# A change to a kernel

A Trainium2 kernel in Tile. Each change is traced through the code before it is run; then its result is given, and at the end why.

## The inputs

From the reference program:

~~~python
kernel_name = 'mk_recurrent_d1_jaxref_r4_53a5fc'
~~~

The reference program's inputs, by name, type and shape:

~~~text
L0_attn_x: float32 [1, 2048, 512]
L0_attn_Wq: float32 [512, 2048]
L0_attn_Wk: float32 [512, 2048]
L0_attn_Wv: float32 [512, 2048]
L0_attn_Wz: float32 [512, 2048]
L0_attn_Wa: float32 [512, 16]
L0_attn_Wb: float32 [512, 16]
L0_attn_conv_q_w: float32 [2048, 4]
L0_attn_conv_k_w: float32 [2048, 4]
L0_attn_conv_v_w: float32 [2048, 4]
L0_attn_norm_w: float32 [2048]
L0_attn_Wout: float32 [2048, 512]
L0_ffn_up_weight: float32 [2048, 512]
L0_ffn_down_weight: float32 [512, 2048]
L0_ffn_up_scale: float32 [2048]
L0_ffn_down_scale: float32 [512]
L0_ffn_output_scale: float32 [1]
~~~

## The kernel

This version passes the check below.

~~~python
from contextlib import ExitStack
import numpy as np
import concourse.bass as bass
import concourse.tile as tile
from concourse import mybir
from concourse._compat import with_exitstack
from concourse.masks import make_identity
F32 = mybir.dt.float32
F32R = mybir.dt.float32r
AF = mybir.ActivationFunctionType
ALU = mybir.AluOpType
PSUM = bass.MemoryType.PSUM
P = 128
S = 2048
HID = 512
H = 16
D = 128
LAGS = 4
HALO = LAGS - 1
CH = H * D
KC = HID // P
NP = H // 2
TB = 512
NTB = S // TB
TC = TB // P
NT = S // P
LW = P // LAGS
FF = 2048
NFC = FF // P
ROPE_BASE = 1000000.0
EPS_LN = 1e-5
EPS_RMS = 1e-6
NORM_MIN = 1e-12
class InOrder:
    def __init__(self, tc, engine):
        self.tc, self.engine = tc, engine
    def __getattr__(self, op):
        def run(*args, **kwargs):
            return self.tc.keep_in_program_order(getattr(self.engine, op)(*args, **kwargs))
        return run
@with_exitstack
def recurrent_layer(ctx: ExitStack, tc: tile.TileContext, a: dict, out: bass.AP):
    nc = tc.nc
    pe, dve = InOrder(tc, nc.tensor), InOrder(tc, nc.vector)
    pool = InOrder(tc, nc.gpsimd)
    loads = {"by": nc.sync}
    const = ctx.enter_context(tc.tile_pool(name="const", bufs=1))
    xnT = const.tile([P, KC, HALO + S], F32, name="xnT")
    ss_acc = const.tile([P, NT], F32, name="ss_acc")
    ident = const.tile([P, P], F32, name="ident")
    of_head = const.tile([P, NP, LW], F32, name="of_head")
    turns = const.tile([P, 4], F32, name="turns")
    w_ab = const.tile([P, KC, LW], F32, name="w_ab")
    no_ab = const.tile([LW, HALO], F32, name="no_ab")
    of_heads = const.tile([P, NP // 2, LW], F32, name="of_heads")
    ones = const.tile([P, LW], F32, name="ones")
    eps_ln = const.tile([P, 1], F32, name="eps_ln")
    eps_rms = const.tile([P, 1], F32, name="eps_rms")
    conv_w = const.tile([P, 3, NP, 2, LAGS], F32, name="conv_w")
    norm_w = const.tile([P, NP, 2], F32, name="norm_w")
    up_scale = const.tile([P, NFC], F32, name="up_scale")
    kept = {n: const.tile([P, NP, 2, HALO], F32, name=f"kept_{n}") for n in ("rq", "rk", "rv", "k", "v")}
    kept_r = const.tile([LW, HALO], F32, name="kept_r")
    dram = ctx.enter_context(tc.tile_pool(name="dram", bufs=1, space=bass.MemoryType.DRAM))
    s_dram = dram.tile([S, HID], F32, name="s_dram")
    ln_dram = [dram.tile([2, TB], F32, name=f"ln_dram{b}") for b in range(NTB)]
    ab_dram = dram.tile([LW, HALO + S], F32, name="ab_dram")
    ss_dram = dram.tile([NTB, TB], F32, name="ss_dram")
    signs_dram = {n: dram.tile([P, NFC, HID], F32R, name=f"{n}_signs") for n in ("up", "down")}
    f_dram = dram.tile([TB, HID], F32, name="f_dram")
    co_dram = [dram.tile([LAGS, LW, TB], F32, name=f"co_dram{b}") for b in range(NTB)]
    att = ctx.enter_context(ExitStack())
    mm = att.enter_context(tc.tile_pool(name="mm", bufs=6, space=PSUM))
    sums = att.enter_context(tc.tile_pool(name="sums", bufs=1, space=PSUM))
    qk = att.enter_context(ExitStack())
    qks = qk.enter_context(tc.tile_pool(name="qks", bufs=1))
    make_identity(nc, ident)
    nc.vector.memset(ones, 1.0)
    nc.vector.memset(eps_ln, EPS_LN)
    nc.vector.memset(eps_rms, EPS_RMS)
    nc.vector.memset(xnT[:, :, 0:HALO], 0.0)
    for n in kept:
        nc.gpsimd.memset(kept[n], 0.0)
    nc.gpsimd.memset(kept_r, 0.0)
    nc.gpsimd.memset(no_ab, 0.0)
    def small_loads():
        nc.sync.dma_start(conv_w, a["conv_w"])
        nc.sync.dma_start(w_ab, a["w_ab"])
        nc.sync.dma_start(ab_dram[:, 0:HALO], no_ab)
        nc.sync.dma_start(turns, a["turns"])
        nc.sync.dma_start(of_head, a["of_head"])
        nc.sync.dma_start(of_heads, a["of_heads"])
        nc.sync.dma_start(norm_w, a["norm_w"])
        nc.sync.dma_start(up_scale, a["up_scale"])
    gates = {}
    def first_layer_norm():
        mv = qks.tile([P, TC, 2], F32, tag="mv", name="mv0", bufs=2)
        rstd = qks.tile([P, TC], F32, tag="rstd", name="rstd0", bufs=2)
        x_in = qks.tile([P, TC, HID], F32, tag="pr", name="x_in0", bufs=2)
        def normalise(c):
            one = slice(c, c + 1)
            nc.scalar.activation(rstd[:, one], mv[:, one, 1], AF.Sqrt, bias=eps_ln)
            dve.reciprocal(rstd[:, one], rstd[:, one])
            dve.tensor_scalar(
                x_in[:, c, :], x_in[:, c, :], mv[:, c, 0:1], rstd[:, one], ALU.subtract, ALU.mult
            )
        for c in range(TC):
            nc.sync.dma_start(x_in[:, c, :], a["x"][c * P : (c + 1) * P, :])
            st = qks.tile([P, 6], F32, tag="st", name=f"st{c}", bufs=2)
            dve.bn_stats(st, x_in[:, c, :])
            dve.bn_aggr(mv[:, c, :], st)
            if c:
                normalise(c - 1)
        normalise(TC - 1)
        return x_in
    def transpose(x_in, idle_work):
        for c in range(TC):
            tp = mm.tile([P, KC, P], F32, tag="mm", name=f"tp{c}")
            for k in range(KC):
                pe.transpose(tp[:, k, :], x_in[:, c, k * P : (k + 1) * P], ident)
            idle_work(TB // 2)
            nc.scalar.copy(xnT[:, :, HALO + c * P : HALO + (c + 1) * P], tp)
    means = {}
    def statistics(b, c):
        if c == 0:
            means[b] = qks.tile([P, TC, 2], F32, tag="mv", name=f"mv{b}", bufs=2)
            nc.sync.dma_start(xnT[:, :, HALO + b * TB : HALO + (b + 1) * TB], a["xT"][b])
        t = b * TC + c
        x_in = qks.tile([P, HID], F32, tag="x_in", name=f"x_in{t}", bufs=1)
        nc.sync.dma_start(x_in, a["x"][t * P : (t + 1) * P, :])
        st = qks.tile([P, 6], F32, tag="st", name=f"st{t}", bufs=2)
        dve.bn_stats(st, x_in)
        dve.bn_aggr(means[b][:, c, :], st)
    def centre(b):
        mv = means.pop(b)
        ln = qks.tile([P, 2, TC], F32, tag="ln", name=f"ln{b}", bufs=2)
        nc.scalar.mul(ln[:, 0, :], mv[:, :, 0], -1.0)
        nc.scalar.activation(ln[:, 1, :], mv[:, :, 1], AF.Sqrt, bias=eps_ln)
        dve.reciprocal(ln[:, 1, :], ln[:, 1, :])
        for i in range(2):
            nc.sync.dma_start(ln_dram[b][i].rearrange("(c p) -> p c", p=P), ln[:, i, :])
        less = ln_dram[b][0:1].partition_broadcast(P)
        for k in range(KC):
            nc.gpsimd.dma_start(
                xnT[:, k : k + 1, HALO + b * TB : HALO + (b + 1) * TB], less, accum_op=ALU.add
            )
    def divide(b):
        rstd = qks.tile([P, TB], F32, tag="rq", name=f"rstd{b}", bufs=1)
        nc.sync.dma_start(rstd, ln_dram[b][1].partition_broadcast(P))
        at = xnT[:, :, HALO + b * TB : HALO + (b + 1) * TB]
        dve.tensor_tensor(at, at, rstd.unsqueeze(1).to_broadcast([P, KC, TB]), ALU.mult)
    def gate_products(b):
        chunks = mm.tile([P, TB], F32, tag="mm", name=f"ab{b}")
        for k in range(KC):
            pe.matmul(
                chunks[LW * k : LW * k + LW, :],
                w_ab[:, k, :],
                xnT[:, k, HALO + b * TB : HALO + (b + 1) * TB],
                start=True,
                stop=True,
                tile_position=(0, LW * k),
            )
        ab = qks.tile([P, TB], F32, tag="rk", name=f"ab_sb{b}", bufs=1)
        nc.scalar.copy(ab, chunks)
        to = ab_dram[:, HALO + b * TB : HALO + (b + 1) * TB]
        nc.gpsimd.dma_start(to, ab[0:LW, :])
        for k in range(1, KC):
            nc.gpsimd.dma_start(to, ab[LW * k : LW * k + LW, :], accum_op=ALU.add)
    def gate(b):
        g = qks.tile([P, TB], F32, tag="gate", name=f"gate{b}", bufs=1)
        other = qks.tile([P, TB], F32, tag="rk", name=f"gate_b{b}", bufs=1)
        for r in range(0, P, H):
            lo = HALO + b * TB - r // LW
            nc.sync.dma_start(g[r : r + H, :], ab_dram[0:H, lo : lo + TB])
            nc.sync.dma_start(other[r : r + H, :], ab_dram[H:, HALO + b * TB : HALO + (b + 1) * TB])
        dve.tensor_tensor(g, g, other, ALU.mult)
        nc.scalar.activation(g, g, AF.Sigmoid)
        gates[b] = g
    weights = {}
    def load(pool, n, p, b):
        w = pool.tile([P, KC, 2 * P], F32, tag="w", name=f"w{n}{p}_{b}", bufs=3)
        loads["by"].dma_start(w, a[f"w{n}"][p])
        weights[n] = w
    def with_halo(pool, name, tag, bufs, p, b):
        t = pool.tile([P, 2, HALO + TB], F32, tag=tag, name=f"{name}_{p}_{b}", bufs=bufs)
        nc.scalar.copy(t[:, :, 0:HALO], kept[name][:, p])
        return t
    def keep_halo(name, t, p, b):
        if b < NTB - 1:
            nc.scalar.copy(kept[name][:, p], t[:, :, TB : TB + HALO])
    def project(n, p, b, to):
        for j in range(2):
            pp = mm.tile([P, TB], F32, tag="mm", name=f"p{n}{j}_{p}_{b}")
            for k in range(KC):
                pe.matmul(
                    pp,
                    weights[n][:, k, j * P : (j + 1) * P],
                    xnT[:, k, HALO + b * TB : HALO + (b + 1) * TB],
                    start=(k == 0),
                    stop=(k == KC - 1),
                )
            nc.scalar.activation(to[:, j, :], pp, AF.Silu)
    def raw_of(pool, n, p, b, bufs=2):
        raw = with_halo(pool, f"r{n}", "raw", bufs, p, b)
        project(n, p, b, raw[:, :, HALO:])
        keep_halo(f"r{n}", raw, p, b)
        return raw
    def convolve(i, p, raw, to):
        for j in range(2):
            nc.scalar.mul(to[:, j, :], raw[:, j, HALO:], conv_w[:, i, p, j, LAGS - 1 : LAGS])
            for w in range(LAGS - 2, -1, -1):
                dve.scalar_tensor_tensor(
                    to[:, j, :],
                    raw[:, j, w : w + TB],
                    conv_w[:, i, p, j, w : w + 1],
                    to[:, j, :],
                    ALU.mult,
                    ALU.add,
                )
    banks = {}
    dots_due = []
    squares_due = []
    outputs_due = []
    def queries(p, b):
        load(qks, "q", p, b)
        q = qks.tile([P, LAGS, 2, TB], F32, tag="q", name=f"q_{p}_{b}", bufs=1)
        q0 = q[:, LAGS - 1]
        convolve(0, p, raw_of(qks, "q", p, b), q0)
        return q
    def turn(q):
        q0, q1 = q[:, LAGS - 1], q[:, LAGS - 2]
        nc.scalar.mul(q1, q0, turns[:, 0:1])
        for j in range(2):
            dve.scalar_tensor_tensor(
                q1[:, j, :], q0[:, 1 - j, :], turns[:, 2 - j : 3 - j], q1[:, j, :], ALU.mult, ALU.add
            )
        for s in range(2, LAGS):
            at = LAGS - 1 - s
            dve.scalar_tensor_tensor(
                q[:, at], q[:, at + 1], turns[:, 3:4], q[:, at + 2], ALU.mult, ALU.subtract
            )
    def products(p, b, q, between=None, beside_k=None):
        n = f"_{p}_{b}"
        load(qks, "k", p, b)
        q0 = q[:, LAGS - 1]
        k = with_halo(qks, "k", "k", 1, p, b)
        raw = raw_of(qks, "k", p, b)
        if p % 2 == 0:
            sum_squares()
        convolve(1, p, raw, k[:, :, HALO:])
        keep_halo("k", k, p, b)
        if between:
            between()
        turn(q)
        if beside_k:
            beside_k()
        sq = [qks.tile([P, 2, TB], F32, tag=f"sq{j}", name=f"sq{j}" + n, bufs=2 - j) for j in range(2)]
        for j in range(2):
            nc.scalar.activation(sq[j][:, 0], q0[:, j], AF.Square)
            nc.scalar.activation(sq[j][:, 1], k[:, j, HALO:], AF.Square)
        nc.gpsimd.dma_start(sq[0], sq[1], accum_op=ALU.add)
        squares_due.append((p, sq[0]))
        def product(to, j, lo, hi):
            k0 = k[:, j, lo : lo + TB]
            k_lags = bass.AP(k0.tensor, k0.offset, [k0.ap[0], [1, hi - lo], k0.ap[1]])
            dve.tensor_tensor(to, q[:, lo:hi, j, :], k_lags, ALU.mult)
        pr = qks.tile([P, LAGS, TB], F32, tag="pr", name="pr0" + n, bufs=2)
        product(pr, 0, 0, LAGS)
        if not b or p % 2 == 0:
            pr1 = qks.tile([P, LAGS, TB], F32, tag="pr", name="pr1" + n, bufs=2)
            product(pr1, 1, 0, LAGS)
            if b:
                nc.gpsimd.dma_start(pr, pr1, accum_op=ALU.add)
            elif p < NP - 1:
                dve.tensor_tensor(pr, pr, pr1, ALU.add)
        else:
            for lo in range(0, LAGS, 2):
                half = qks.tile([P, 2, TB], F32, tag="half", name=f"half{lo}" + n, bufs=1)
                product(half, 1, lo, lo + 2)
                dve.tensor_tensor(pr[:, lo : lo + 2], pr[:, lo : lo + 2], half, ALU.add)
        if not b:
            prs = [pr, pr1] if p == NP - 1 else [pr]
            dots_due.append([p, prs, of_head[:, p], p == NP - 1, True])
            return
        for h in range(0, P, D // 2):
            first, second = slice(h, h + D // 4), slice(h + D // 4, h + D // 2)
            if p % 2 == 0:
                nc.gpsimd.dma_start(pr[first], pr[second], accum_op=ALU.add)
            else:
                both = dots_due[-1][1][0]
                nc.gpsimd.dma_start(both[second], pr[first])
                nc.gpsimd.dma_start(both[second], pr[second], accum_op=ALU.add)
        if p % 2 == 0:
            dots_due.append([p, [pr], of_heads[:, p // 2], p == NP - 2, False])
        else:
            dots_due[-1][-1] = True
    def add(to, s, heads, src, start, stop):
        rows = to[LW * s : LW * s + LW, :]
        pe.matmul(rows, heads, src, start=start, stop=stop, tile_position=(0, LW * s))
    def sum_squares():
        if not squares_due:
            return
        if squares_due[0][0] == 0:
            banks["squares"] = sums.tile([P, TB], F32, tag="squares", name="squares")
        for p, sq in squares_due:
            for i in (1, 0):
                add(banks["squares"], 2 * (p % 2) + 1 - i, of_head[:, p], sq[:, i, :], p < 2, p >= NP - 2)
        squares_due.clear()
    def sum_dots():
        p, prs, heads, last, _ = dots_due.pop(0)
        if p == 0:
            banks["dots"] = sums.tile([P, TB], F32, tag="dots", name="dots")
        for pr in prs:
            for s in range(LAGS):
                src = pr[:, LAGS - 1 - s, :]
                add(banks["dots"], s, heads, src, p == 0, last and pr is prs[-1])
    def sums_of_o(b):
        so = mm.tile([P, TB], F32, tag="mm", name=f"so{b}")
        for j in range(2):
            add(so, j, ones, squares[b][:, j], True, True)
        row = vs.tile([P, HID], F32, tag="part", name=f"so_sb{b}", bufs=3)
        nc.scalar.copy(row[0 : 2 * LW], so[0 : 2 * LW])
        nc.gpsimd.dma_start(ss_dram[b : b + 1], row[0:1])
        nc.gpsimd.dma_start(ss_dram[b : b + 1], row[LW : LW + 1], accum_op=ALU.add)
    squares = {}
    rows = {}
    def norms(b):
        sqs = banks["squares"]
        r = qks.tile([P, HALO + TB], F32, tag="r", name=f"r{b}", bufs=1)[0 : 2 * LW]
        nc.scalar.copy(r[0:LW, 0:HALO], kept_r)
        sq2 = qks.tile([P, TB], F32, tag="rk", name=f"sq2{b}", bufs=1)[0 : 2 * LW]
        nc.scalar.copy(sq2, sqs[2 * LW :, :])
        norm = r[:, HALO:]
        dve.tensor_tensor(norm, sq2, sqs[0 : 2 * LW, :], ALU.add)
        dve.tensor_scalar_max(norm, norm, NORM_MIN * NORM_MIN)
        nc.scalar.activation(norm, norm, AF.Sqrt)
        rows[b] = r
    def norms_in_rows(b):
        r = rows[b]
        dve.reciprocal(r[:, HALO:], r[:, HALO:])
        if b < NTB - 1:
            nc.scalar.copy(kept_r, r[0:LW, TB : TB + HALO])
        rk = qks.tile([P, TB], F32, tag="rk", name=f"rk{b}", bufs=1)
        rq = qks.tile([P, TB], F32, tag="rq", name=f"rq{b}", bufs=1)
        for s in range(LAGS):
            at = slice(LW * s, LW * s + LW)
            nc.sync.dma_start(rq[at, :], r[LW :, HALO:])
            nc.sync.dma_start(rk[at, :], r[0:LW, HALO - s : HALO - s + TB])
        rows[b] = rk, rq
    def coefficients(b):
        dots = banks["dots"]
        rk, rq = rows.pop(b)
        dve.tensor_tensor(rq, rq, gates.pop(b), ALU.mult)
        dve.scalar_tensor_tensor(rk, dots, 1.0 / D**0.5, rk, ALU.mult, ALU.mult)
        dve.tensor_tensor(rk, rk, rq, ALU.mult)
        nc.sync.dma_start(co_dram[b].rearrange("s r t -> (s r) t"), rk)
    gated = {}
    def values(p, b, raw):
        v = with_halo(vs, "v", "v", 1, p, b)
        convolve(2, p, raw, v[:, :, HALO:])
        keep_halo("v", v, p, b)
        return v
    def load_wo(p, b):
        wo = vs.tile([P, 2, HID], F32, tag="wo", name=f"wo_{p}_{b}", bufs=3)
        loads["by"].dma_start(wo, a["wo"][p])
        return wo
    def gates_of_output(p, b):
        z = vs.tile([P, 2, TB], F32, tag="z", name=f"z_{p}_{b}", bufs=1)
        project("z", p, b, z)
        return z
    def weighted(p, b, v):
        n = f"_{p}_{b}"
        o = vs.tile([P, 2, TB], F32, tag="o", name="o" + n, bufs=1)
        for s in range(LAGS):
            if s % 2 == 0:
                bc = vs.tile([P, 2, TB], F32, tag="bc", name=f"bc{s}" + n, bufs=3)
                for h in range(2):
                    row = co_dram[b][s : s + 2, 2 * p + h, :]
                    loads["by"].dma_start(
                        bc[h * D // 2 : (h + 1) * D // 2], row.partition_broadcast(D // 2)
                    )
            b2 = bc[:, s % 2].unsqueeze(1).to_broadcast([P, 2, TB])
            v_s = v[:, :, HALO - s : HALO - s + TB]
            if s == 0:
                dve.tensor_tensor(o, v_s, b2, ALU.mult)
            else:
                te = vs.tile([P, 2, TB], F32, tag="te", name=f"te{s}" + n, bufs=2)
                dve.tensor_tensor(te, v_s, b2, ALU.mult)
                dve.tensor_tensor(o, o, te, ALU.add)
        if p == 0:
            squares[b] = vs.tile([P, 2, TB], F32, tag="ss", name=f"ss{b}", bufs=1)
            nc.scalar.activation(squares[b], o, AF.Square)
        else:
            o2 = vs.tile([P, 2, TB], F32, tag="o2", name="o2" + n, bufs=1)
            nc.scalar.activation(o2, o, AF.Square)
            pool.dma_start(squares[b], o2, accum_op=ALU.add)
        return o
    def gated_output(p, b, o, z, wo):
        oz = vs.tile([P, 2, TB], F32, tag="oz", name=f"oz_{p}_{b}", bufs=3)
        for j in range(2):
            dve.scalar_tensor_tensor(
                oz[:, j, :], o[:, j, :], norm_w[:, p, j : j + 1], z[:, j, :], ALU.mult, ALU.mult
            )
        gated[p] = oz, wo
        if p % 2 == 1:
            pairs = gated.pop(p - 1), gated.pop(p)
            outputs_due.append(lambda midway: output_projection(p, b, midway, *pairs))
        if p == NP - 1:
            outputs_due.append(lambda midway: sums_of_o(b))
    def output_projection(p, b, midway, *pairs):
        for c in range(TC):
            if midway and c == TC // 2:
                midway()
            po = mm.tile([P, HID], F32, tag="mm", name=f"po{c}_{p}_{b}")
            for i, (of, w) in enumerate(pairs):
                for j in range(2):
                    pe.matmul(
                        po,
                        of[:, j, c * P : (c + 1) * P],
                        w[:, j, :],
                        start=(i == 0 and j == 0),
                        stop=(i == 1 and j == 1),
                    )
            part = vs.tile([P, HID], F32, tag="part", name=f"part{c}_{p}_{b}", bufs=3)
            nc.scalar.copy(part, po)
            t = b * TC + c
            rows = s_dram[t * P : (t + 1) * P, :]
            if p == 1:
                nc.gpsimd.dma_start(rows, part)
            else:
                nc.gpsimd.dma_start(rows, part, accum_op=ALU.add)
    def output_projections(midway=None):
        if midway and not outputs_due:
            midway()
        while outputs_due:
            outputs_due.pop(0)(midway)
            midway = None
    first_due = []
    def step(p, b, beside_q=None, beside_k=None):
        at = b >= 0
        change = p == 0 and at
        q = queries(p, b + 1)
        if beside_q:
            beside_q()
        if change and b:
            sum_squares()
            norms(b)
        due = bool(dots_due) and dots_due[0][-1]
        if change and not b:
            def beside_k():
                norms(b)
                norms_in_rows(b)
        products(p, b + 1, q, (lambda: norms_in_rows(b)) if change and b else None, beside_k)
        if p == NP - 1 and b + 2 < NTB:
            gate_products(b + 2)
        if at:
            load(vs, "v", p, b)
            raw = raw_of(vs, "v", p, b, 1)
        if first_due:
            first_due.pop()()
        if at:
            v = values(p, b, raw)
        output_projections(sum_dots if due else None)
        if change:
            coefficients(b)
        if at:
            load(vs, "z", p, b)
            wo = load_wo(p, b)
            z = gates_of_output(p, b)
            out_of = lambda: gated_output(p, b, weighted(p, b, v), z, wo)
            if change:
                first_due.append(out_of)
            else:
                out_of()
        if p == 1 and at:
            gate(b + 1)
        if b + 2 < NTB:
            if p < TC:
                statistics(b + 2, p)
            if p == TC - 1:
                centre(b + 2)
            elif p == 5:
                divide(b + 2)
    still = qks.tile([P, 2, HALO + TB], F32, tag="raw", name="still", bufs=2)
    nc.vector.memset(still[:, 0, :], 0.0)
    unread = mm.tile([P, TB], F32, tag="mm", name="unread")
    def idle_work(n):
        pe.matmul(unread[:, 0:n], still[:, 0, 0:P], still[:, 0, 0:n], start=True, stop=True)
    for n in (TB, TB, TB // 2):
        idle_work(n)
    x_in = first_layer_norm()
    small_loads()
    transpose(x_in, idle_work)
    def in_two_terms(pool, x, tag, bufs, shape, name):
        hi = pool.tile(shape, F32R, tag=f"{tag}_hi", name=f"{name}_hi", bufs=bufs)
        lo = pool.tile(shape, F32R, tag=f"{tag}_lo", name=f"{name}_lo", bufs=bufs)
        dve.tensor_copy(hi, x)
        dve.tensor_tensor(lo, x, hi, ALU.subtract)
        return hi, lo
    def tokens(b):
        return xnT[:, :, HALO + b * TB : HALO + (b + 1) * TB]
    def up_projection(ph, pool, f, b, up_f, xs):
        for k in range(KC):
            for i, term in enumerate(xs):
                pe.matmul(
                    ph,
                    up_f[:, k, :],
                    term[:, k, :],
                    start=(k == 0 and i == 0),
                    stop=(k == KC - 1 and i == 1),
                )
        hid = pool.tile([P, TB], F32, tag="hid", name=f"hid{f}_{b}", bufs=3)
        nc.scalar.activation(hid, ph, AF.Relu, scale=up_scale[:, f : f + 1])
        return in_two_terms(pool, hid, "hid", 5, [P, TB], f"hid{f}_{b}")
    G = 4
    with tc.tile_pool(name="pre", bufs=1, side="right") as pre:
        signs = {}
        def fetch(g, which):
            for f in range(G * g, G * g + G):
                raw = pre.tile([P, HID], F32, tag="raw", name=f"pre_{which}_raw{f}", bufs=4)
                src = a[which][f]
                nc.sync.dma_start(raw, src.rearrange("p k m -> p (k m)") if which == "up" else src)
                sign = pre.tile([P, HID], F32R, tag="sign", name=f"pre_{which}{f}", bufs=8)
                nc.scalar.activation(sign, raw, AF.Sign)
                nc.gpsimd.dma_start(signs_dram[which][:, f], sign)
                signs[which, f] = sign
        hids = {}
        def ups(lo, hi):
            for f in range(lo, hi):
                up_f = signs.pop(("up", f)).rearrange("p (k m) -> p k m", k=KC)
                ph = mm.tile([P, TB], F32, tag="mm", name=f"ph{f}")
                hids[f] = up_projection(ph, pre, f, 0, up_f, xs)
        def downs(g, lo, hi):
            for c in range(lo, hi):
                pf = mm.tile([P, HID], F32, tag="mm", name=f"pf{g}_{c}")
                for f in range(G * g, G * g + G):
                    for i, term in enumerate(hids[f]):
                        pe.matmul(
                            pf,
                            term[:, c * P : (c + 1) * P],
                            signs["down", f],
                            start=(f == G * g and i == 0),
                            stop=(f == G * g + G - 1 and i == 1),
                        )
                part = pre.tile([P, HID], F32, tag="part", name=f"f{g}_{c}", bufs=3)
                nc.scalar.copy(part, pf)
                to = f_dram[c * P : (c + 1) * P, :]
                if g == 0:
                    nc.gpsimd.dma_start(to, part)
                else:
                    nc.gpsimd.dma_start(to, part, accum_op=ALU.add)
        xs = in_two_terms(pre, tokens(0), "xs", 1, [P, KC, TB], "xs0")
        for p in range(NP):
            g = p // 2
            if p == 0:
                def first_ups():
                    fetch(0, "up")
                    ups(0, G)
                step(p, -1, None, first_ups)
            elif p % 2 == 0:
                step(p, -1, lambda: ups(G * g, G * g + 2), lambda: ups(G * g + 2, G * g + G))
            else:
                step(p, -1, lambda: downs(g, 0, 2), lambda: downs(g, 2, TC))
            if p < NP - 1:
                fetch((p + 1) // 2, "down" if p % 2 == 0 else "up")
            if p == 0:
                gate_products(0)
            elif p == 2:
                gate(0)
    vs = att.enter_context(tc.tile_pool(name="vs", bufs=1, side="right"))
    for b in range(NTB - 1):
        for p in range(NP):
            step(p, b)
    last = NTB - 1
    loads["by"] = InOrder(tc, nc.sync)
    load(vs, "v", 0, last)
    raw = raw_of(vs, "v", 0, last, 1)
    load(vs, "v", 1, last)
    load(vs, "z", 0, last)
    sum_squares()
    norms(last)
    norms_in_rows(last)
    v = values(0, last, raw)
    raw = raw_of(vs, "v", 1, last, 1)
    load(vs, "v", 2, last)
    wo = load_wo(0, last)
    sum_dots()
    coefficients(last)
    output_projections()
    qk.close()
    ffw = ctx.enter_context(tc.tile_pool(name="ffw", bufs=1))
    up = ffw.tile([P, NFC, HID], F32R, name="up")
    NFD = 4
    first_down = ffw.tile([P, NFD, HID], F32R, name="first_down")
    down_scale = ffw.tile([P, HID], F32, name="down_scale")
    out_scale = ffw.tile([P, 1], F32, name="out_scale")
    rms = ffw.tile([P, NT], F32, name="rms")
    def ups_ahead(f, ph):
        hids.append((1, f, up_projection(ph, ffw, f, 1, up_of(f), xs)))
    def up_of(f):
        return up[:, f].rearrange("p (k m) -> p k m", k=KC)
    v_weights = {}
    for p in range(NP + 1):
        if 1 < p < NP:
            weights["v"] = v_weights.pop(p)
            raw = raw_of(vs, "v", p, last, 1)
        if p:
            z = gates_of_output(p - 1, last)
        if p % 2 == 1:
            output_projections()
        if 0 < p < NP:
            load(vs, "z", p, last)
            v = values(p, last, raw)
        if p and p + 2 < NP:
            load(vs, "v", p + 2, last)
        if p + 2 < NP:
            v_weights[p + 2] = weights["v"]
        if p:
            gated_output(p - 1, last, o, z, wo)
        if p < NP:
            o = weighted(p, last, v)
        if 0 < p < NP:
            wo = load_wo(p, last)
        if p < NP:
            some = slice(2 * p, 2 * p + 2)
            pool.dma_start(up[:, some], signs_dram["up"][:, some])
        else:
            pool.dma_start(first_down, signs_dram["down"][:, 0:NFD])
        if p == 4:
            xs = in_two_terms(ffw, tokens(1), "xs", 1, [P, KC, TB], "xs1")
    hids = []
    for f in range(2):
        ups_ahead(f, mm.tile([P, TB], F32, tag="mm", name=f"ph{f}_1"))
    output_projections()
    nc.sync.dma_start(down_scale, a["down_scale"].partition_broadcast(P))
    nc.sync.dma_start(out_scale, a["out_scale"].partition_broadcast(P))
    nc.sync.dma_start(ss_acc, ss_dram.rearrange("b (c p) -> p (b c)", p=P))
    nc.scalar.activation(rms, ss_acc, AF.Sqrt, bias=eps_rms, scale=1.0 / CH)
    dve.reciprocal(rms, rms)
    att.close()
    with tc.tile_pool(name="ff", bufs=1, side="right") as ff, tc.tile_pool(
        name="ph", bufs=3, space=PSUM
    ) as phs, tc.tile_pool(name="pf", bufs=1, space=PSUM) as pfs:
        down = ff.tile([P, NFC - NFD, HID], F32R, name="down")
        for f in range(NFD, NFC, G):
            nc.gpsimd.dma_start(down[:, f - NFD : f - NFD + G], signs_dram["down"][:, f : f + G])
        def ends(b, banks=None):
            loaded = []
            for c in range(TC):
                t = b * TC + c
                rows = slice(t * P, (t + 1) * P)
                x = ff.tile([P, HID], F32, tag="x", name=f"x{t}", bufs=4)
                nc.sync.dma_start(x, a["x"][rows, :])
                y = ff.tile([P, HID], F32, tag="y", name=f"y{t}", bufs=4)
                nc.sync.dma_start(y, s_dram[rows, :])
                g = ff.tile([P, HID], F32, tag="g", name=f"g{t}", bufs=4)
                if not banks:
                    nc.sync.dma_start(g, f_dram[rows, :])
                loaded.append((rows, x, y, g))
            def scale(c):
                g = loaded[c][-1]
                dve.scalar_tensor_tensor(
                    g, banks[c] if banks else g, out_scale, down_scale, ALU.mult, ALU.mult
                )
            def gate(c):
                rows, x, y, g = loaded[c]
                t = b * TC + c
                nc.scalar.activation(g, g, AF.Silu)
                dve.scalar_tensor_tensor(g, y, rms[:, t : t + 1], g, ALU.mult, ALU.mult)
                dve.tensor_tensor(g, g, x, ALU.add)
                nc.sync.dma_start(out[rows, :], g)
            return scale, gate
        def down_projection(c, f, terms):
            for i, term in enumerate(terms):
                pe.matmul(
                    pf[c],
                    term[:, c * P : (c + 1) * P],
                    first_down[:, f] if f < NFD else down[:, f - NFD],
                    start=(f == 0 and i == 0),
                    stop=(f == NFC - 1 and i == 1),
                )
        for b in range(1, NTB):
            pf = [pfs.tile([P, HID], F32, name=f"pf{c}") for c in range(TC)]
            for f in range(2, NFC + 2):
                ub, uf = (b, f) if f < NFC else (b + 1, f - NFC)
                if uf == 0 and ub < NTB:
                    xs = ahead
                if ub < NTB:
                    ph = phs.tile([P, TB], F32, name="ph")
                    hids.append((ub, uf, up_projection(ph, ffw, uf, ub, up_of(uf), xs)))
                if b == 1 and f == 2:
                    scale, gate = ends(0)
                if b == 1 and f in (6, 8, 10, 12):
                    scale(f // 2 - 3)
                    gate(f // 2 - 3)
                if b > 1 and f < 2 + TC:
                    gate(f - 2)
                if f == NFC - 4 and b + 1 < NTB:
                    ahead = in_two_terms(
                        ff if b == 1 else ffw, tokens(b + 1), "xs", 1, [P, KC, TB], f"xs{b + 1}"
                    )
                if b == last and f >= NFC - 3:
                    continue
                _, df, terms = hids.pop(0)
                for c in range(TC):
                    down_projection(c, df, terms)
            scale, gate = ends(b, pf)
            if b == last:
                for cs in (0, 1), (2,), (3,):
                    for _, df, terms in hids:
                        for c in cs:
                            down_projection(c, df, terms)
                    for c in cs:
                        scale(c)
                        if c:
                            gate(c - 1)
                gate(TC - 1)
            else:
                for c in range(TC):
                    scale(c)
def _by_pairs(w):
    w = w.reshape(*w.shape[:-1], NP, 2, 2, D // 2)
    return np.swapaxes(w, -2, -3).reshape(*w.shape[:-4], NP, 2, P)
def _laid_out(i):
    a = {"x": i["L0_attn_x"].reshape(S, HID)}
    a["xT"] = a["x"].reshape(NTB, TB, KC, P).transpose(0, 3, 2, 1)
    for n in "qkvz":
        w = _by_pairs(i[f"L0_attn_W{n}"].reshape(KC, P, CH))
        a[f"w{n}"] = w.transpose(2, 1, 0, 3, 4).reshape(NP, P, KC, 2 * P)
    a["wo"] = _by_pairs(i["L0_attn_Wout"].T).transpose(1, 3, 2, 0)
    w_ab = np.concatenate([i[f"L0_attn_W{n}"] for n in "ab"], axis=1)
    a["w_ab"] = w_ab.reshape(KC, P, LW).transpose(1, 0, 2)
    conv = [_by_pairs(i[f"L0_attn_conv_{n}_w"].T) for n in "qkv"]
    a["conv_w"] = np.stack(conv).transpose(4, 0, 2, 3, 1)
    a["norm_w"] = _by_pairs(i["L0_attn_norm_w"]).transpose(2, 0, 1)
    a["up"] = i["L0_ffn_up_weight"].reshape(NFC, P, KC, P).transpose(0, 3, 2, 1)
    a["down"] = i["L0_ffn_down_weight"].T.reshape(NFC, P, HID)
    a["up_scale"] = i["L0_ffn_up_scale"].reshape(NFC, P).T
    a["down_scale"] = i["L0_ffn_down_scale"]
    a["out_scale"] = i["L0_ffn_output_scale"]
    return a
def _constants():
    f = np.float32
    inv = f(1.0) / f(ROPE_BASE) ** (np.arange(0, D, 2, dtype=f) / f(D))
    turn = np.tile(inv.astype(np.float64), 2)
    turns = np.stack([np.cos(turn), np.sin(turn), -np.sin(turn), 2 * np.cos(turn)], axis=1)
    row = np.arange(LW) % H
    half = np.arange(P) // 64
    of_head = (row[None, None, :] == 2 * np.arange(NP)[None, :, None] + half[:, None, None])
    second = np.arange(P) % 64 // 32
    head = 4 * np.arange(NP // 2)[None, :] + (2 * second + half)[:, None]
    of_heads = row[None, None, :] == head[:, :, None]
    return {
        "of_heads": of_heads.astype(f),
        "turns": turns.astype(f),
        "of_head": of_head.astype(f),
    }
def kernel(**inputs):
    import concourse.bacc as bacc
    from concourse.bass_utils import run_bass_kernel_spmd
    inputs = {n: np.asarray(v) for n, v in inputs.items()}
    laid = {**_laid_out(inputs), **_constants()}
    nc = bacc.Bacc("TRN2", target_bir_lowering=False, num_devices=1)
    arrays, args = {}, {}
    for n, v in laid.items():
        v = np.ascontiguousarray(v)
        arrays[f"in_{n}_dram"] = v
        args[n] = nc.dram_tensor(
            f"in_{n}_dram", v.shape, mybir.dt.from_np(v.dtype), kind="ExternalInput"
        ).ap()
    out = nc.dram_tensor("out_0_dram", (S, HID), F32, kind="ExternalOutput").ap()
    with tile.TileContext(nc) as tc:
        recurrent_layer(tc, args, out)
    r = run_bass_kernel_spmd(nc, [arrays], core_ids=[0])
    return r.results[0]["out_0_dram"].reshape(1, S, HID)
~~~

## The check

Each version is built for the chip and then run in the instruction-level simulator with its race detector on. The run must end, and the outputs must be finite and agree with the reference within bounds. A version can fail by a data race, a semaphore race, a deadlock, NaN or inf, wrong values, a read of memory that it has not written, or a refusal by the build. The simulator fills memory that was never written with NaN and refuses most reads of bytes that still belong to an earlier tile. Tile gives a tile its slot at its first write; tiles of one tag take their slots in the order in which the code first writes them, while other ready work may be reordered; a deadlock over slots is found when the kernel is built. The race detector takes semaphore waits and drains, with what follows from them, as order. Queue order serves between TensorE's matmuls and transposes, except in the row-tile case below; on another engine it does not order a compute instruction's write after an earlier compute instruction's read, whatever the distance. It also counts as data races, when nothing orders them, two engines on one PSUM bank and 32-partition quadrant, reads included; two matmuls from different row tiles of one tiling mode into one bank and quadrant; and two Pool instructions in which different Q7 cores both read or both write the same 16 partitions, the cores being counted from each operand's start partition. A wait on an engine's compute instruction covers its earlier compute instructions. Most reads of SBUF or PSUM bytes last written under another tensor's name are refused, padding included.

## Change 1, to the kernel above

~~~diff
--- before.py
+++ after.py
@@ -43,6 +43,7 @@
     nc = tc.nc
     pe, dve = InOrder(tc, nc.tensor), InOrder(tc, nc.vector)
     pool = InOrder(tc, nc.gpsimd)
+    act = InOrder(tc, nc.scalar)
     loads = {"by": nc.sync}
     const = ctx.enter_context(tc.tile_pool(name="const", bufs=1))
     xnT = const.tile([P, KC, HALO + S], F32, name="xnT")
@@ -97,29 +98,39 @@
         mv = qks.tile([P, TC, 2], F32, tag="mv", name="mv0", bufs=2)
         rstd = qks.tile([P, TC], F32, tag="rstd", name="rstd0", bufs=2)
         x_in = qks.tile([P, TC, HID], F32, tag="pr", name="x_in0", bufs=2)
+        def measure(c):
+            st = qks.tile([P, 6], F32, tag="st", name=f"st{c}", bufs=2)
+            dve.bn_stats(st, x_in[:, c, :])
+            dve.bn_aggr(mv[:, c, :], st)
+            one = slice(c, c + 1)
+            act.activation(rstd[:, one], mv[:, one, 1], AF.Sqrt, bias=eps_ln)
         def normalise(c):
             one = slice(c, c + 1)
-            nc.scalar.activation(rstd[:, one], mv[:, one, 1], AF.Sqrt, bias=eps_ln)
             dve.reciprocal(rstd[:, one], rstd[:, one])
             dve.tensor_scalar(
                 x_in[:, c, :], x_in[:, c, :], mv[:, c, 0:1], rstd[:, one], ALU.subtract, ALU.mult
             )
-        for c in range(TC):
-            nc.sync.dma_start(x_in[:, c, :], a["x"][c * P : (c + 1) * P, :])
-            st = qks.tile([P, 6], F32, tag="st", name=f"st{c}", bufs=2)
-            dve.bn_stats(st, x_in[:, c, :])
-            dve.bn_aggr(mv[:, c, :], st)
-            if c:
-                normalise(c - 1)
-        normalise(TC - 1)
-        return x_in
-    def transpose(x_in, idle_work):
-        for c in range(TC):
+        def transpose(c):
             tp = mm.tile([P, KC, P], F32, tag="mm", name=f"tp{c}")
             for k in range(KC):
                 pe.transpose(tp[:, k, :], x_in[:, c, k * P : (k + 1) * P], ident)
-            idle_work(TB // 2)
-            nc.scalar.copy(xnT[:, :, HALO + c * P : HALO + (c + 1) * P], tp)
+            act.copy(xnT[:, :, HALO + c * P : HALO + (c + 1) * P], tp)
+        for c in range(TC):
+            nc.sync.dma_start(x_in[:, c, :], a["x"][c * P : (c + 1) * P, :])
+        for half in range(2):
+            for c in range(2 * half, 2 * half + 2):
+                measure(c)
+            for c in range(2 * half, 2 * half + 2):
+                normalise(c)
+        transpose(0)
+        idle_work(TB // 2)
+        transpose(1)
+        idle_work(TB // 2)
+        def second_half():
+            transpose(2)
+            transpose(3)
+        return second_half
+    means = {}
     means = {}
     def statistics(b, c):
         if c == 0:
@@ -188,7 +199,26 @@
     def keep_halo(name, t, p, b):
         if b < NTB - 1:
             nc.scalar.copy(kept[name][:, p], t[:, :, TB : TB + HALO])
+    def first_product(to, second_half):
+        pps = [mm.tile([P, TB], F32, tag="mm", name=f"pq{j}_0_0") for j in range(2)]
+        for lo in range(0, TB, TB // 2):
+            for j in range(2):
+                for k in range(KC):
+                    pe.matmul(
+                        pps[j][:, lo : lo + TB // 2],
+                        weights["q"][:, k, j * P : (j + 1) * P],
+                        xnT[:, k, HALO + lo : HALO + lo + TB // 2],
+                        start=(k == 0),
+                        stop=(k == KC - 1),
+                    )
+                if lo == j == 0:
+                    second_half()
+        for j in range(2):
+            nc.scalar.activation(to[:, j, :], pps[j], AF.Silu)
     def project(n, p, b, to):
+        if n == "q" and p == b == 0:
+            first_product(to, second_half)
+            return
         for j in range(2):
             pp = mm.tile([P, TB], F32, tag="mm", name=f"p{n}{j}_{p}_{b}")
             for k in range(KC):
@@ -222,7 +252,8 @@
     squares_due = []
     outputs_due = []
     def queries(p, b):
-        load(qks, "q", p, b)
+        if p or b:
+            load(qks, "q", p, b)
         q = qks.tile([P, LAGS, 2, TB], F32, tag="q", name=f"q_{p}_{b}", bufs=1)
         q0 = q[:, LAGS - 1]
         convolve(0, p, raw_of(qks, "q", p, b), q0)
@@ -274,10 +305,11 @@
             elif p < NP - 1:
                 dve.tensor_tensor(pr, pr, pr1, ALU.add)
         else:
-            for lo in range(0, LAGS, 2):
-                half = qks.tile([P, 2, TB], F32, tag="half", name=f"half{lo}" + n, bufs=1)
-                product(half, 1, lo, lo + 2)
-                dve.tensor_tensor(pr[:, lo : lo + 2], pr[:, lo : lo + 2], half, ALU.add)
+            product(q[:, :, 1], 1, 0, LAGS)
+            if p == 1:
+                nc.gpsimd.dma_start(pr, q[:, :, 1], accum_op=ALU.add)
+            else:
+                dve.tensor_tensor(pr, pr, q[:, :, 1], ALU.add)
         if not b:
             prs = [pr, pr1] if p == NP - 1 else [pr]
             dots_due.append([p, prs, of_head[:, p], p == NP - 1, True])
@@ -460,13 +492,18 @@
             first_due.pop()()
         if at:
             v = values(p, b, raw)
-        output_projections(sum_dots if due else None)
+        midway = sum_dots if due else None
+        late = at and p == 2
+        if not late:
+            output_projections(midway)
         if change:
             coefficients(b)
         if at:
             load(vs, "z", p, b)
             wo = load_wo(p, b)
             z = gates_of_output(p, b)
+            if late:
+                output_projections(midway)
             out_of = lambda: gated_output(p, b, weighted(p, b, v), z, wo)
             if change:
                 first_due.append(out_of)
@@ -488,9 +525,9 @@
         pe.matmul(unread[:, 0:n], still[:, 0, 0:P], still[:, 0, 0:n], start=True, stop=True)
     for n in (TB, TB, TB // 2):
         idle_work(n)
-    x_in = first_layer_norm()
+    second_half = first_layer_norm()
+    load(qks, "q", 0, 0)
     small_loads()
-    transpose(x_in, idle_work)
     def in_two_terms(pool, x, tag, bufs, shape, name):
         hi = pool.tile(shape, F32R, tag=f"{tag}_hi", name=f"{name}_hi", bufs=bufs)
         lo = pool.tile(shape, F32R, tag=f"{tag}_lo", name=f"{name}_lo", bufs=bufs)
@@ -584,6 +621,9 @@
     raw = raw_of(vs, "v", 1, last, 1)
     load(vs, "v", 2, last)
     wo = load_wo(0, last)
+    z_weights = {0: weights["z"]}
+    load(vs, "z", 1, last)
+    z_weights[1] = weights["z"]
     sum_dots()
     coefficients(last)
     output_projections()
@@ -605,11 +645,14 @@
             weights["v"] = v_weights.pop(p)
             raw = raw_of(vs, "v", p, last, 1)
         if p:
+            weights["z"] = z_weights.pop(p - 1)
             z = gates_of_output(p - 1, last)
         if p % 2 == 1:
             output_projections()
+        if 1 < p < NP:
+            load(vs, "z", p, last)
+            z_weights[p] = weights["z"]
         if 0 < p < NP:
-            load(vs, "z", p, last)
             v = values(p, last, raw)
         if p and p + 2 < NP:
             load(vs, "v", p + 2, last)
@@ -662,13 +705,23 @@
                 dve.scalar_tensor_tensor(
                     g, banks[c] if banks else g, out_scale, down_scale, ALU.mult, ALU.mult
                 )
-            def gate(c):
-                rows, x, y, g = loaded[c]
+            def silu(c):
+                g = loaded[c][-1]
+                nc.scalar.activation(g, g, AF.Silu)
+            def by_y(c):
+                _, _, y, g = loaded[c]
                 t = b * TC + c
-                nc.scalar.activation(g, g, AF.Silu)
                 dve.scalar_tensor_tensor(g, y, rms[:, t : t + 1], g, ALU.mult, ALU.mult)
+            def plus_x(c):
+                rows, x, _, g = loaded[c]
                 dve.tensor_tensor(g, g, x, ALU.add)
                 nc.sync.dma_start(out[rows, :], g)
+            def gate(c):
+                silu(c)
+                by_y(c)
+                plus_x(c)
+            if b == last:
+                return scale, silu, by_y, plus_x
             return scale, gate
         def down_projection(c, f, terms):
             for i, term in enumerate(terms):
@@ -704,18 +757,31 @@
                 _, df, terms = hids.pop(0)
                 for c in range(TC):
                     down_projection(c, df, terms)
-            scale, gate = ends(b, pf)
             if b == last:
-                for cs in (0, 1), (2,), (3,):
-                    for _, df, terms in hids:
-                        for c in cs:
-                            down_projection(c, df, terms)
-                    for c in cs:
+                scale, silu, by_y, plus_x = ends(b, pf)
+                n = len(hids)
+                def downs(c, lo, hi):
+                    for _, df, terms in hids[lo:hi]:
+                        down_projection(c, df, terms)
+                    if hi == n:
                         scale(c)
-                        if c:
-                            gate(c - 1)
-                gate(TC - 1)
+                        silu(c)
+                downs(0, 0, n - 1)
+                downs(1, 0, 2)
+                downs(0, n - 1, n)
+                downs(1, 2, n)
+                by_y(0)
+                plus_x(0)
+                by_y(1)
+                downs(2, 0, n)
+                plus_x(1)
+                by_y(2)
+                downs(3, 0, n)
+                plus_x(2)
+                by_y(3)
+                plus_x(3)
             else:
+                scale, gate = ends(b, pf)
                 for c in range(TC):
                     scale(c)
 def _by_pairs(w):
~~~

### Trace

1. The hunks in order.
   - `act` is added as an in-order wrapper for ScalarE.
   - `first_layer_norm` now loads all four chunks, measures and normalises them by halves, transposes chunks 0 and 1, and returns `second_half`, which transposes 2 and 3. It touches `mv`, `rstd`, `st`, the `x_in0` tile (tag `pr`), `mm` banks and `xnT`. `means = {}` appears twice.
   - `first_product` computes the first q projection in two column halves and calls `second_half()` inside; `project` diverts to it.
   - `queries` skips the load for (0, 0), and that load moves up after `first_layer_norm`.
   - `products`, odd p with b > 0: the second product is written in place over `q[:, :, 1]`; tag `half` is gone.
   - `step`: at p == 2 the output projections move behind the z projection.
   - Tail: z weights are loaded one head earlier (tag `w`, 3 slots).
   - `ends` is split for the last block, with down projections reordered.

2. Layer norm front. `measure(0)` and `measure(1)` use both `st` slots; `measure(2)` reuses a slot after `bn_aggr` of chunk 0. `act.activation(rstd[:, one], ...)` reads `mv` written by the preceding `bn_aggr`, and `normalise` reads that `rstd` column afterwards. `idle_work` is a closure of `recurrent_layer`, defined before `second_half = first_layer_norm()` runs, so the name resolves at the call. The second `means = {}` rebinds an empty dict before any use.

3. What is in `xnT` when `first_layer_norm` returns? `nc.vector.memset(xnT[:, :, 0:HALO], 0.0)` writes columns 0..2. `transpose(0)` writes `HALO + 0 : HALO + 128` = 3..130, and `transpose(1)` writes 131..258. Columns 259..514 are left for `transpose(2)` and `transpose(3)`, which sit in `second_half` and have not been traced yet.

4. Who calls `second_half`? Only `project("q", 0, 0, ...)`, through `first_product(to, second_half)` under `if lo == j == 0`. That `project` is reached by `raw_of` in `queries(p, b + 1)` in `step(0, -1, None, first_ups)`, the first trip of `for p in range(NP)` under the `pre` pool.

5. Is anything reading columns 259..514 before that? After `small_loads()` the main line defines functions, opens `pre`, and executes the unchanged line `xs = in_two_terms(pre, tokens(0), "xs", 1, [P, KC, TB], "xs0")`, directly before that loop. `tokens(0)` is `xnT[:, :, HALO : HALO + TB]`, columns 3..514. Inside, `dve.tensor_copy(hi, x)` and `dve.tensor_tensor(lo, x, hi, ALU.subtract)` read all 512. In the version before, `transpose(x_in, idle_work)` had written all four chunks ahead of this line; the diff removes that call and does not move `xs`.

6. Could the scheduler put the copies of chunks 2 and 3 in front? Dependences follow program order of accesses. The later `act.copy(xnT[:, :, 259:387], tp)` is a write after the traced read, so it must wait for the `xs` reads. The reads have no producer for those columns. `statistics` loads `xT` only for block 2 onwards in this phase, through `statistics(b + 2, p)`: with b = -1 that is block 1, columns 515..1026. So no other instruction supplies 259..514. `xnT` lives in the `const` pool, which is never recycled, so those bytes were never written in the run.

7. Correction to the block named in step 6: `b + 2` with b = -1 is block 1 throughout, and it too is traced after the `xs` line. The conclusion stands: the read covers half of its columns unwritten. The NaN fill would then enter `xs0`'s hi and lo terms and, by `ups`, every hidden unit for tokens 256..511.

8. Does the build stop earlier, by a slot deadlock at this front? `mm` has 6 slots. In first-write order come `unread`, `tp0`, `tp1`, `pq0`, then `tp2`, `tp3`, `pq1`. `tp0` and `tp1` are released by ScalarE copies which wait on PE for their data; `unread` has no later access than the `idle_work` after `transpose(1)`. The read of `xs` waits on nothing from the later copies, so the order is DVE read, then ScalarE write, without a cycle.

9. `first_product` banks. Each `pps[j]` is 512 fp32, one bank. The group at lo = 256 begins with `start=True`, which, as the Trainium skill states for PSUM, clears the bits of the whole bank and not the data. The lo = 0 group in that bank has already ended at k = 3, so its values remain. The q weights are loaded by `load(qks, "q", 0, 0)` before use.

10. In-place product. `product(q[:, :, 1], 1, 0, LAGS)` reads `q[:, 0:4, 1, :]` and writes the same [P, 4, 512] pattern, equal element for element. The earlier Square of `q0[:, 1]` is a tracked reader. At p == 1 the accumulating DMA reads it from SBUF and adds into `pr`; later DMAs on `pr` depend on it through Tile.

11. Step at p == 2. `sum_dots` now follows the z projection on PE. The `pr` tag has 2 slots, and `pr1` of p = 2 needs the slot that `sum_dots` frees. The z projection needs the `z` slot, freed by `gated_output(1)`, already traced on DVE before the stalled product. The `wo` tag holds wo0, wo1 and wo2 in 3 slots, and `oz` holds 2 of 3. No loop is found.

12. Tail `w` slots. Before the loop z0, v2 and z1 are live. At p = 1 z0 is consumed and v3 takes its place; at p = 2 v2 and z1 are consumed, then z2 and v4 come in; at p = 7 z7 is loaded and p = 8 pops it. Never more than 3 are live, and each `pop` finds its key.

13. Last block. `downs(0, 0, n - 1)`, then `downs(0, n - 1, n)` covers each term once, likewise for 1, 2 and 3; the accumulators lie in four separate tiles, and `scale(c)` follows the `stop` matmul.

14. The other hunks hold on the printed lines. The `xs` read of 256 unwritten columns of `xnT` is certain on every schedule and comes first. The unwritten read itself is the earlier event, ahead of any NaN in the output. The forecast is a failure by a read of memory never written, with NaN as the nearest alternative label.

Verdict before the run: it reads memory that it has not written, or goes out of bounds (chance of passing: 4 in 100).

### Result

The version read memory that it had not written, or went out of bounds.

~~~text
RuntimeError: Attempt to read data for sbuf tensor xnT_58 (id: 6) accessed memory that's partially uninitialized
~~~

## Trying a fix

Step 5 found it: `xnT_58` is `xnT`, partly uninitialized because `xs0` reads columns 3 to 514 when only 0 to 258 are written. The split must follow `second_half()`; `first_ups` runs after `queries`, just before its first consumer, `ups(0, G)`, so it fits.

~~~diff
--- before.py
+++ after.py
@@ -587,9 +587,10 @@
                 else:
                     nc.gpsimd.dma_start(to, part, accum_op=ALU.add)
-        xs = in_two_terms(pre, tokens(0), "xs", 1, [P, KC, TB], "xs0")
         for p in range(NP):
             g = p // 2
             if p == 0:
                 def first_ups():
+                    nonlocal xs
+                    xs = in_two_terms(pre, tokens(0), "xs", 1, [P, KC, TB], "xs0")
                     fetch(0, "up")
                     ups(0, G)
~~~

All four copies into `xnT` are now traced before `xs0` reads it, so Tile makes the read wait for them. `nonlocal xs` binds the name that `ups` reads. No tile or slot is added; VectorE only takes the split after `turn(q)`, and nothing before it there waits on `ups`. The remaining risk is a fault later in the kernel that the early stop hid, in the step at p == 2 or the tail; their slot counts close. Chance of passing: 86 in 100.

The patched version passed the check.

The run bears out that the read now follows all four copies. By the code, the deferred second half still sits inside the first q product. The patched version was not run on a chip. This is a cure: the data dependence is real, and it adds no order beyond it except that VectorE takes the split later, after `turn(q)`. The change's other hunks passed only together, so none is proven alone.

## Why change 1 failed

Tile orders a read after the writes traced before it, so a reader traced ahead of its producer gets no producer. The first half follows from step 6 of the trace; the refusal of unwritten bytes comes from the check's statement.

In the earlier kernel the line was safe because `transpose(x_in, idle_work)` had written all four chunks. A chip would be harmed too: by the code, the up projection for tokens 256 to 511 would use bytes the kernel had not yet written (not run).

The trace in hindsight. Step 5 decided it, with steps 3 and 4 supplying the written columns and the late caller. Two statements are false. Step 6 says `xT` is loaded "only for block 2 onwards in this phase"; with b = -1, `statistics(b + 2, p)` loads block 1, columns 515 to 1026, as step 7 corrects. Step 1 says that the tail's z weights are loaded one head earlier; only the load for head 1 moves in front of the loop, and those for heads 2 to 7 stay in their own head's trip, ahead of `values` as before.

The patched version keeps the in-place product, the late output projections, the tail z loads and the reordered last block, so the doubts closed in steps 9 to 13 are settled for the simulator. The failing version itself was built and reached the simulator, so the deadlock considered in step 8 was not there. The NaN spread in step 7 was not run, since the read itself was refused.

To carry over. When a change defers part of a buffer's writes, as into a callback, list every reader of any of that part traced between the old place of the writes and the new one. Here one unmoved line read all 512 columns with 256 still unwritten.
